# Nucleus step: the XF product's evacuation, the turned-block moves and the sync engine's loads and stores are rescheduled

A Trainium2 kernel in raw Bass, reviewed for correctness before it was run.

## The reference

~~~python
import numpy as np
import jax
import jax.numpy as jnp
def _softmax(x, axis=-1):
    return jax.nn.softmax(x, axis=axis)
def _gelu(x):
    return jax.nn.gelu(x, approximate=True)
def _silu(x):
    return jax.nn.silu(x)
def _sigmoid(x):
    return jax.nn.sigmoid(x)
def _layernorm(x, axis=-1, eps=1e-05):
    m = jnp.mean(x, axis=axis, keepdims=True)
    v = jnp.var(x, axis=axis, keepdims=True)
    return (x - m) / jnp.sqrt(v + eps)
def _scatter_add(tgt, idx, src, axis=0):
    return tgt.at[idx].add(src)
def _segment_sum(src, seg, n):
    return jax.ops.segment_sum(src, seg, n)
kernel_name = 'mk_adj_preln_d4_adj_r2_b6d3b1'
def setup_inputs(seed: int=0):
    np.random.seed(seed)
    _w = jnp.asarray
    def _rec_inputs():
        import jax
        import jax.numpy as jnp
        _gk = jax.random.key(seed)
        x = -0.0002928 + 1 * jax.random.normal(jax.random.fold_in(_gk, 1), (2048, 512), jnp.float32)
        _a = jax.random.bernoulli(jax.random.fold_in(_gk, 2), 0.00390625, (2048, 2048))
        _a = jnp.logical_or(_a, jnp.swapaxes(_a, -1, -2))
        _a = jnp.logical_or(_a, jnp.eye(2048, dtype=bool))
        _af = _a.astype(jnp.float32)
        adj = _af
        return (x, adj)
    x, adj = _rec_inputs()
    def _L0_gnn_setup():
        import jax, jax.numpy as jnp
        import numpy as np
        N = 2048
        D_IN = 512
        H = 16
        DH = D_IN // H
        ALPHA = 0.2
        MASK_VAL = -65500.0
        key = jax.random.key(seed)
        ks = jax.random.split(key, 7)
        x = jax.random.normal(ks[0], (N, D_IN), dtype=jnp.float32)
        adj = jax.random.randint(ks[1], (N, N), 0, 2).astype(jnp.float32)
        s = 1.0 / np.sqrt(D_IN)
        W_seq = jax.random.normal(ks[2], (D_IN, D_IN), dtype=jnp.float32) * s
        a1 = jax.random.normal(ks[3], (DH,), dtype=jnp.float32) / np.sqrt(DH)
        a2 = jax.random.normal(ks[4], (DH,), dtype=jnp.float32) / np.sqrt(DH)
        W_out = jax.random.normal(ks[5], (D_IN, D_IN), dtype=jnp.float32) * s
        b_out = jax.random.normal(ks[6], (D_IN,), dtype=jnp.float32) * 0.01
        return {'x': x, 'adj': adj, 'W_seq': W_seq, 'a1': a1, 'a2': a2, 'W_out': W_out, 'b_out': b_out}
    _L0_gnn_all = _L0_gnn_setup()
    _L0_gnn_in = {k: v for k, v in _L0_gnn_all.items() if k in ('W_seq', 'a1', 'a2', 'W_out', 'b_out')}
    del _L0_gnn_all
    def _L1_gnn_setup():
        import jax, jax.numpy as jnp
        import numpy as np
        D_IN, D_ATTN, STEPS = (512, 64, 2)
        P_TOP, TAU, LN_EPS = (0.9, 1.0, 1e-05)
        N = 2048
        def _xavier(key, shape):
            fan_in, fan_out = (shape[0], shape[1])
            lim = jnp.sqrt(6.0 / (fan_in + fan_out))
            return jax.random.uniform(key, shape, jnp.float32, -lim, lim)
        def _adj_from_feats(Xa, W1, W2, W3):
            Q = Xa @ W1
            K = Xa @ W3
            logits = Q @ W2 @ K.T / TAU
            n = logits.shape[1]
            order = jnp.argsort(-logits, axis=1)
            vals = jnp.take_along_axis(logits, order, axis=1)
            probs = jax.nn.softmax(vals, axis=1)
            csum = jnp.cumsum(probs, axis=1)
            k_i = jnp.sum(csum < P_TOP, axis=1) + 1
            keep = jnp.arange(n)[None, :] < k_i[:, None]
            masked_sorted = jnp.where(keep, vals, -jnp.inf)
            rows = jnp.arange(n)[:, None]
            masked = jnp.full_like(logits, -jnp.inf).at[rows, order].set(masked_sorted)
            return jax.nn.softmax(masked, axis=1)
        key = jax.random.key(seed)
        ks = jax.random.split(key, 12)
        X = jax.random.normal(ks[0], (N, D_IN), jnp.float32)
        S = jax.random.uniform(ks[1], (N, N), jnp.float32)
        W1 = _xavier(ks[2], (D_IN, D_ATTN))
        W3 = _xavier(ks[3], (D_IN, D_ATTN))
        W2 = _xavier(ks[4], (D_ATTN, D_ATTN))
        U1_0 = _xavier(ks[5], (D_IN, D_IN))
        U1_1 = _xavier(ks[6], (D_IN, D_IN))
        U2_0 = _xavier(ks[7], (D_IN, D_IN))
        U2_1 = _xavier(ks[8], (D_IN, D_IN))
        gamma = jnp.ones((D_IN,), jnp.float32)
        beta = jnp.zeros((D_IN,), jnp.float32)
        return {'X': X, 'S': S, 'W1': W1, 'W2': W2, 'W3': W3, 'U1_0': U1_0, 'U1_1': U1_1, 'U2_0': U2_0, 'U2_1': U2_1, 'gamma': gamma, 'beta': beta}
    _L1_gnn_all = _L1_gnn_setup()
    _L1_gnn_in = {k: v for k, v in _L1_gnn_all.items() if k in ('W1', 'W2', 'W3', 'U1_0', 'U1_1', 'U2_0', 'U2_1', 'gamma', 'beta')}
    del _L1_gnn_all
    def _L2_gnn_setup():
        import jax, jax.numpy as jnp
        import numpy as np
        import math
        SENT_DIM = 512
        N_SENT = 2048
        key = jax.random.key(seed)
        ks = jax.random.split(key, 8)
        D = SENT_DIM
        s = 1.0 / math.sqrt(D)
        return {'sent_embed': jax.random.normal(ks[0], (N_SENT, D), dtype=jnp.float32), 'adj_tensor': jax.random.randint(ks[1], (N_SENT, N_SENT), 0, 2).astype(jnp.float32), 'W_q': jax.random.uniform(ks[2], (D, D), jnp.float32, -s, s), 'b_q': jax.random.uniform(ks[3], (D,), jnp.float32, -s, s), 'W_k': jax.random.uniform(ks[4], (D, D), jnp.float32, -s, s), 'b_k': jax.random.uniform(ks[5], (D,), jnp.float32, -s, s), 'W_v': jax.random.uniform(ks[6], (D, D), jnp.float32, -s, s), 'b_v': jax.random.uniform(ks[7], (D,), jnp.float32, -s, s)}
    _L2_gnn_all = _L2_gnn_setup()
    _L2_gnn_in = {k: v for k, v in _L2_gnn_all.items() if k in ('W_q', 'b_q', 'W_k', 'b_k', 'W_v', 'b_v')}
    del _L2_gnn_all
    def _L3_gnn_setup():
        import jax, jax.numpy as jnp
        import numpy as np
        ALPHA = 0.2
        NEG = -9000000000000000.0
        N, NFEAT, NHID, NHEADS = (2048, 512, 64, 8)
        EMB = NHID * NHEADS
        key = jax.random.key(seed)
        ks = jax.random.split(key, 16)
        x = jax.random.normal(ks[0], (N, NFEAT), dtype=jnp.float32)
        adj = (jax.random.uniform(ks[1], (N, N)) < 0.01).astype(jnp.float32)
        adj = jnp.maximum(adj, jnp.eye(N, dtype=jnp.float32))
        s = 0.05
        W = jax.random.normal(ks[2], (NHEADS, NFEAT, NHID), dtype=jnp.float32) * s
        a1 = jax.random.normal(ks[3], (NHEADS, NHID), dtype=jnp.float32) * s
        a2 = jax.random.normal(ks[4], (NHEADS, NHID), dtype=jnp.float32) * s
        W1 = jax.random.normal(ks[5], (EMB // 2, EMB), dtype=jnp.float32) * s
        b1 = jnp.zeros((EMB // 2,), dtype=jnp.float32)
        W2 = jax.random.normal(ks[6], (NFEAT // 4, EMB // 2), dtype=jnp.float32) * s
        b2 = jnp.zeros((NFEAT // 4,), dtype=jnp.float32)
        W3 = jax.random.normal(ks[7], (NFEAT // 2, NFEAT // 4), dtype=jnp.float32) * s
        b3 = jnp.zeros((NFEAT // 2,), dtype=jnp.float32)
        W4 = jax.random.normal(ks[8], (NFEAT, NFEAT // 2), dtype=jnp.float32) * s
        b4 = jnp.zeros((NFEAT,), dtype=jnp.float32)
        return {'x': x, 'adj': adj, 'W': W, 'a1': a1, 'a2': a2, 'W1': W1, 'b1': b1, 'W2': W2, 'b2': b2, 'W3': W3, 'b3': b3, 'W4': W4, 'b4': b4}
    _L3_gnn_all = _L3_gnn_setup()
    _L3_gnn_in = {k: v for k, v in _L3_gnn_all.items() if k in ('W', 'a1', 'a2', 'W1', 'b1', 'W2', 'b2', 'W3', 'b3', 'W4', 'b4')}
    del _L3_gnn_all
    return {'x': x, 'adj': adj, 'L0_gnn_W_seq': _L0_gnn_in['W_seq'], 'L0_gnn_a1': _L0_gnn_in['a1'], 'L0_gnn_a2': _L0_gnn_in['a2'], 'L0_gnn_W_out': _L0_gnn_in['W_out'], 'L0_gnn_b_out': _L0_gnn_in['b_out'], 'L1_gnn_W1': _L1_gnn_in['W1'], 'L1_gnn_W2': _L1_gnn_in['W2'], 'L1_gnn_W3': _L1_gnn_in['W3'], 'L1_gnn_U1_0': _L1_gnn_in['U1_0'], 'L1_gnn_U1_1': _L1_gnn_in['U1_1'], 'L1_gnn_U2_0': _L1_gnn_in['U2_0'], 'L1_gnn_U2_1': _L1_gnn_in['U2_1'], 'L1_gnn_gamma': _L1_gnn_in['gamma'], 'L1_gnn_beta': _L1_gnn_in['beta'], 'L2_gnn_W_q': _L2_gnn_in['W_q'], 'L2_gnn_b_q': _L2_gnn_in['b_q'], 'L2_gnn_W_k': _L2_gnn_in['W_k'], 'L2_gnn_b_k': _L2_gnn_in['b_k'], 'L2_gnn_W_v': _L2_gnn_in['W_v'], 'L2_gnn_b_v': _L2_gnn_in['b_v'], 'L3_gnn_W': _L3_gnn_in['W'], 'L3_gnn_a1': _L3_gnn_in['a1'], 'L3_gnn_a2': _L3_gnn_in['a2'], 'L3_gnn_W1': _L3_gnn_in['W1'], 'L3_gnn_b1': _L3_gnn_in['b1'], 'L3_gnn_W2': _L3_gnn_in['W2'], 'L3_gnn_b2': _L3_gnn_in['b2'], 'L3_gnn_W3': _L3_gnn_in['W3'], 'L3_gnn_b3': _L3_gnn_in['b3'], 'L3_gnn_W4': _L3_gnn_in['W4'], 'L3_gnn_b4': _L3_gnn_in['b4']}
def reference(x, adj, L0_gnn_W_seq, L0_gnn_a1, L0_gnn_a2, L0_gnn_W_out, L0_gnn_b_out, L1_gnn_W1, L1_gnn_W2, L1_gnn_W3, L1_gnn_U1_0, L1_gnn_U1_1, L1_gnn_U2_0, L1_gnn_U2_1, L1_gnn_gamma, L1_gnn_beta, L2_gnn_W_q, L2_gnn_b_q, L2_gnn_W_k, L2_gnn_b_k, L2_gnn_W_v, L2_gnn_b_v, L3_gnn_W, L3_gnn_a1, L3_gnn_a2, L3_gnn_W1, L3_gnn_b1, L3_gnn_W2, L3_gnn_b2, L3_gnn_W3, L3_gnn_b3, L3_gnn_W4, L3_gnn_b4):
    import jax
    import jax.numpy as jnp
    def _L0_gnn_ref(x, adj, W_seq, a1, a2, W_out, b_out):
        import jax, jax.numpy as jnp
        import numpy as np
        N = 2048
        D_IN = 512
        H = 16
        DH = D_IN // H
        ALPHA = 0.2
        MASK_VAL = -65500.0
        seq = (x @ W_seq).reshape(N, H, DH)
        score1 = jnp.einsum('nhd,d->hn', seq, a1)
        score2 = jnp.einsum('nhd,d->hn', seq, a2)
        scores = score1[:, :, None] + score2[:, None, :]
        scores = jax.nn.leaky_relu(scores, negative_slope=ALPHA)
        scores = scores + (1.0 - adj)[None, :, :] * MASK_VAL
        attn = jax.nn.softmax(scores, axis=-1)
        hidden = jnp.einsum('hij,jhd->ihd', attn, seq).reshape(N, D_IN)
        hidden = hidden @ W_out + b_out
        return jax.nn.elu(hidden)
    def _L1_gnn_ref(X, S, W1, W2, W3, U1_0, U1_1, U2_0, U2_1, gamma, beta):
        import jax, jax.numpy as jnp
        import numpy as np
        D_IN, D_ATTN, STEPS = (512, 64, 2)
        P_TOP, TAU, LN_EPS = (0.9, 1.0, 1e-05)
        N = 2048
        def _xavier(key, shape):
            fan_in, fan_out = (shape[0], shape[1])
            lim = jnp.sqrt(6.0 / (fan_in + fan_out))
            return jax.random.uniform(key, shape, jnp.float32, -lim, lim)
        def _adj_from_feats(Xa, W1, W2, W3):
            Q = Xa @ W1
            K = Xa @ W3
            logits = Q @ W2 @ K.T / TAU
            n = logits.shape[1]
            order = jnp.argsort(-logits, axis=1)
            vals = jnp.take_along_axis(logits, order, axis=1)
            probs = jax.nn.softmax(vals, axis=1)
            csum = jnp.cumsum(probs, axis=1)
            k_i = jnp.sum(csum < P_TOP, axis=1) + 1
            keep = jnp.arange(n)[None, :] < k_i[:, None]
            masked_sorted = jnp.where(keep, vals, -jnp.inf)
            rows = jnp.arange(n)[:, None]
            masked = jnp.full_like(logits, -jnp.inf).at[rows, order].set(masked_sorted)
            return jax.nn.softmax(masked, axis=1)
        n = X.shape[0]
        S = S + jnp.eye(n, dtype=X.dtype)
        R = S / jnp.clip(S.sum(axis=1, keepdims=True), 1e-12)
        Z = jnp.zeros_like(X)
        Xf, Xa = (X, X)
        U1s, U2s = ((U1_0, U1_1), (U2_0, U2_1))
        for s in range(STEPS):
            A = _adj_from_feats(Xa, W1, W2, W3)
            Xf = R @ Xf
            Xa = A @ Xa
            Z = Z + (Xf @ U1s[s] + Xa @ U2s[s])
        Y = X + Z
        mu = Y.mean(axis=-1, keepdims=True)
        var = Y.var(axis=-1, keepdims=True)
        return (Y - mu) * jax.lax.rsqrt(var + LN_EPS) * gamma + beta
    def _L2_gnn_ref(sent_embed, adj_tensor, W_q, b_q, W_k, b_k, W_v, b_v):
        import jax, jax.numpy as jnp
        import numpy as np
        import math
        SENT_DIM = 512
        N_SENT = 2048
        q = sent_embed @ W_q.T + b_q
        k = sent_embed @ W_k.T + b_k
        v = sent_embed @ W_v.T + b_v
        scale = 1.0 / math.sqrt(sent_embed.shape[-1])
        z = scale * (q @ k.T)
        spare_z = z * adj_tensor
        spare_z = jnp.where(spare_z == 0.0, jnp.asarray(-10000.0, spare_z.dtype), spare_z)
        attn = jax.nn.softmax(spare_z, axis=1)
        out = attn @ v
        return jax.nn.relu(out)
    def _L3_gnn_ref(x, adj, W, a1, a2, W1, b1, W2, b2, W3, b3, W4, b4):
        import jax, jax.numpy as jnp
        import numpy as np
        ALPHA = 0.2
        NEG = -9000000000000000.0
        N, NFEAT, NHID, NHEADS = (2048, 512, 64, 8)
        EMB = NHID * NHEADS
        Wh = jnp.einsum('nf,hfd->hnd', x, W)
        e_src = jnp.einsum('hnd,hd->hn', Wh, a1)
        e_dst = jnp.einsum('hnd,hd->hn', Wh, a2)
        e = jax.nn.leaky_relu(e_src[:, :, None] + e_dst[:, None, :], ALPHA)
        e = jnp.where(adj[None] > 0, e, NEG)
        att = jax.nn.softmax(e, axis=-1)
        h = jnp.einsum('hnm,hmd->hnd', att, Wh)
        h = jax.nn.elu(h)
        enc = jnp.transpose(h, (1, 0, 2)).reshape(x.shape[0], -1)
        out = jax.nn.relu(enc @ W1.T + b1)
        out = jax.nn.relu(out @ W2.T + b2)
        out = jax.nn.relu(out @ W3.T + b3)
        out = out @ W4.T + b4
        return out
    h = jnp.maximum(_layernorm(x, axis=-1), 0.0)
    x = x + _L0_gnn_ref(h, adj, L0_gnn_W_seq, L0_gnn_a1, L0_gnn_a2, L0_gnn_W_out, L0_gnn_b_out)
    h = jnp.maximum(_layernorm(x, axis=-1), 0.0)
    x = x + _L1_gnn_ref(h, adj, L1_gnn_W1, L1_gnn_W2, L1_gnn_W3, L1_gnn_U1_0, L1_gnn_U1_1, L1_gnn_U2_0, L1_gnn_U2_1, L1_gnn_gamma, L1_gnn_beta)
    h = jnp.maximum(_layernorm(x, axis=-1), 0.0)
    x = x + _L2_gnn_ref(h, adj, L2_gnn_W_q, L2_gnn_b_q, L2_gnn_W_k, L2_gnn_b_k, L2_gnn_W_v, L2_gnn_b_v)
    h = jnp.maximum(_layernorm(x, axis=-1), 0.0)
    x = x + _L3_gnn_ref(h, adj, L3_gnn_W, L3_gnn_a1, L3_gnn_a2, L3_gnn_W1, L3_gnn_b1, L3_gnn_W2, L3_gnn_b2, L3_gnn_W3, L3_gnn_b3, L3_gnn_W4, L3_gnn_b4)
    return x
_drawn_inputs = setup_inputs
def setup_inputs(seed=0):
    import zlib
    import numpy as np
    out = dict(_drawn_inputs(seed))
    spreads = {'L1_gnn_gamma': (1.0, 0.2),
     'L1_gnn_beta': (0.0, 0.1),
     'L3_gnn_b1': (0.0, 0.8),
     'L3_gnn_b2': (0.0, 0.674),
     'L3_gnn_b3': (0.0, 0.268),
     'L3_gnn_b4': (0.0, 0.1)}
    factors = {'L0_gnn_b_out': 3.574,
     'L2_gnn_W_q': 8.0,
     'L2_gnn_b_q': 31.228,
     'L2_gnn_W_k': 8.0,
     'L2_gnn_b_k': 64.0,
     'L2_gnn_b_v': 5.32,
     'L3_gnn_a1': 64.0,
     'L3_gnn_a2': 24.955}
    for name, (base, spread) in spreads.items():
        noise = np.random.default_rng([zlib.crc32(name.encode()), seed]).standard_normal(out[name].shape)
        drawn = base * np.exp(spread * noise) if base else spread * noise
        out[name] = jnp.asarray(drawn.astype(out[name].dtype))
    for name, factor in factors.items():
        out[name] = (out[name] * factor).astype(out[name].dtype)
    return out
~~~

## The kernel before

This version passed the check below.

Parts that the change does not touch are left out, as marked.

~~~python
import concourse.bass as bass
from concourse import mybir
import math
from contextlib import ExitStack, contextmanager
F32 = mybir.dt.float32
BF16 = mybir.dt.bfloat16
ALU = mybir.AluOpType
ACT = mybir.ActivationFunctionType
AX = mybir.AxisListType
RMAX = bass.bass_isa.ReduceOp.max
P = 128
N = 2048
D = 512
T = N // P
KD = D // P
BANK = 512
LN_EPS = 1e-5
TOP_EXPONENT = 76.0
SLOPE = 0.2
TOP_P = 0.9
DEPTH = 9.94
HALVINGS = 16
V_COLS = 1536
S_COLS = N - V_COLS
NOTHING = -10000.0
# ... lines 26 to 33 left out
class Core:
    WORDS = 53000
    def __init__(self, nc, ctx):
        self.nc, self.ctx = nc, ctx
        self.sb = ctx.enter_context(nc.sbuf_tensor("arena", [P, self.WORDS], F32))
        self.ps = ctx.enter_context(nc.psum_tensor("banks", [P, 8 * BANK], F32))
        self.at = 0
    def take(self, words, at=None):
        if at is not None:
            self.at = at
        a = self.at
# ... lines 45 to 49 left out
    def sem(self, name):
        self.sems.append(self.stack.enter_context(self.nc.semaphore(name)))
# ... lines 52 to 106 left out
def front(core, m, tag, x_dram, weights, loads=(), project=None, evac_dve=None, evac_act=None, banks=6,
          natural=None, prepare=None, pool_first=None, prepare_pe=None, act_own=False, dve_own=True):
    nc = core.nc
    sem = lambda n: core.sem(f"{tag}_{n}")
    X = core.take(T * D, m.ring).rearrange("p (t d) -> p t d", t=T)
# ... lines 112 to 119 left out
    TC = T // 4
    with nc.Block() as block:
# ... lines 122 to 130 left out
        def _(dve):
# ... lines 132 to 137 left out
            nc.vector.tensor_scalar_add(m.var[:, :], m.mv[:, :, 1], LN_EPS).then_inc(stats, 1)
            if prepare is not None:
                dve.wait_ge(w_in, 16 * len(weights))
                prepare(nc, dve, own)
# ... lines 142 to 146 left out
            dve.sem_inc(ht_ready, 2)
            if evac_dve is not None:
                dve.sem_inc(dve_out, 2)
            with dve.Fori(0, T // 2) as p:
                for u in range(2):
                    dve.wait_ge(t_done, p * 2 + (u + 1 + 2))
                    dve.wait_ge(mm_done, p * 2 + (u + 1))
                    nc.vector.tensor_copy(hT[:, u], core.bank(u).rearrange("p (k n) -> p k n", k=KD)) \
                        .then_inc(ht_ready, 1)
                if evac_dve is not None:
                    for u in range(2):
                        dve.wait_ge(mm_done, p * 2 + (u + 1 + 2))
                        evac_dve(nc, p * 2 + u, u).then_inc(dve_out, 1)
        @block.scalar
        def _(act):
            act.wait_ge(stats, 1)
            nc.scalar.activation(m.std[:, :], m.var[:, :], ACT.Sqrt).then_inc(root, 1)
            act.wait_ge(norm, 1)
            if evac_act is not None:
                act.sem_inc(act_out, 2)
            def normalise(t, u, ahead):
                act.wait_ge(t_done, ahead + 1)
                if natural is not None:
                    act.wait_ge(nat_out, ahead + 1)
                nc.scalar.activation(hs[:, u], tile(X, t), ACT.Relu, bias=cols(m.nmr, t, 1),
                                     scale=cols(m.rstd, t, 1)).then_inc(h_ready, 1)
            with act.Fori(0, T // 2) as p:
                for u in range(2):
                    normalise(p * 2 + u, u, p * 2 + u)
                if evac_act is not None:
                    for u in range(2):
                        act.wait_ge(mm_done, p * 2 + (u + 1 + 2))
                        evac_act(nc, p * 2 + u, u).then_inc(act_out, 1)
        @block.tensor
        def _(pe):
            pe.wait_ge(w_in, 16 * len(weights))
            if prepare is not None:
                pe.wait_ge(prep, 1)
            pe.sem_inc(t_done, 2)
            pe.sem_inc(mm_done, 2)
            with pe.Fori(0, T // 2) as p:
# ... lines 188 to 194 left out
                for u in range(2):
                    pe.wait_ge(ht_ready, p * 2 + (u + 1 + 2))
                    if evac_dve is not None:
                        pe.wait_ge(dve_out, p * 2 + (u + 1))
                    if evac_act is not None:
                        pe.wait_ge(act_out, p * 2 + (u + 1))
                    project(nc, hT[:, u], u).then_inc(mm_done, 1)
        @block.gpsimd
        def _(pool):
            if pool_first is not None:
                pool_first(nc, pool)
            if natural is not None:
                pool.sem_inc(nat_out, 2)
                with pool.Fori(0, T // 2) as p:
# ... lines 209 to 216 left out
def graph_attention(core, m, tag, heads, x_dram, adjT, w_dram, a1_dram, a2_dram, c_dram, degree):
    nc = core.nc
    H, DH = heads, D // heads
    m.adj_loads += 1
    W = core.take(KD * D, m.w).rearrange("p (k d) -> p k d", k=KD)
# ... lines 222 to 224 left out
    V = core.take(T * D, m.big_c).rearrange("p (t d) -> p t d", t=T)
# ... lines 226 to 228 left out
    S = core.take(T * 2 * H, m.free).rearrange("p (t h) -> p t h", t=T)
    G, FF = (core.take(T * H).rearrange("p (t h) -> p t h", t=T) for _ in range(2))
# ... lines 231 to 294 left out
    Q = 32
    IB = N // BANK
# ... lines 297 to 308 left out
    def heads_in_pairs(eng, head):
        head(0, 0, False)
        with eng.Fori(0, H // 2 - 1) as p:
            head(p * 2 + 1, 1, True)
            head(p * 2 + 2, 0, True)
        head(H - 1, 1, True)
    with nc.Block() as block:
        @block.sync
# ... lines 317 to 395 left out
        def _(pe):
# ... lines 397 to 405 left out
            def head(h, par, before):
                def products(jt, v):
                    pe.wait_ge(prob_done, h * T + (jt + 3))
                    pe.wait_ge(v_ready, h * T + (jt + 1))
                    for b in range(nb):
                        for i in range(IB):
                            last = nc.tensor.matmul(sums(par, b)[i * Q:(i + 1) * Q, :], Vs[:, v, b * Q:(b + 1) * Q],
                                                    Pt[:, v, i * BANK:(i + 1) * BANK], start=False, stop=False,
                                                    skip_group_check=True)
                    last.then_inc(mm_done, 1)
                pe.wait_ge(fin_done, h + 1)
                for b in range(nb):
                    nc.tensor.matmul(sums(par, b), m.zeros[:, 0:P], m.zeros[:, :], start=True, stop=False,
                                     skip_group_check=True)
                for jt in range(4):
                    products(jt, jt % 2)
# ... lines 422 to 434 left out
def mix_out(core, m, tag, hid, x_dram, w_dram, b_dram, y_dram):
    nc = core.nc
    sem = lambda n: core.sem(f"{tag}_{n}")
    X = core.take(T * D, m.ring).rearrange("p (t d) -> p t d", t=T)
    hs = core.take(2 * D).rearrange("p (u d) -> p u d", u=2)
    hT = core.take(2 * D).rearrange("p (u k n) -> p u k n", u=2, k=KD)
    W = core.take(KD * D, m.w).rearrange("p (k d) -> p k d", k=KD)
# ... lines 442 to 456 left out
                sp.dma_start(rows(y_dram, t), tile(X, t)).then_inc(stored, 16)
            sp.wait_ge(stored, 16 * T + 32)
        @block.scalar
        def _(act):
            with act.Fori(0, T // 2) as p:
                for u in range(2):
                    act.wait_ge(t_done, p * 2 + (u + 1))
                    nc.scalar.activation(hs[:, u], tile(hid, p * 2 + u), ACT.Copy).then_inc(h_ready, 1)
                for u in range(2):
                    act.wait_ge(lo_ready, p * 2 + (u + 1))
                    nc.scalar.activation(ex[:, u], lo[:, u], ACT.Exp).then_inc(ex_ready, 1)
        @block.tensor
        def _(pe):
            pe.wait_ge(loaded, 48)
            pe.sem_inc(t_done, 2)
            pe.sem_inc(mm_done, 2)
            with pe.Fori(0, T // 2) as p:
                for u in range(2):
                    pe.wait_ge(h_ready, p * 2 + (u + 1))
                    pe.wait_ge(ht_ready, p * 2 + (u + 1))
                    for k in range(KD):
                        last = nc.tensor.transpose(core.bank(u)[:, k * P:(k + 1) * P],
                                                   hs[:, u, k * P:(k + 1) * P], m.ident[:, :])
                    last.then_inc(t_done, 1)
                for u in range(2):
                    pe.wait_ge(ht_ready, p * 2 + (u + 3))
                    pe.wait_ge(biased, p * 2 + (u + 1))
                    accumulate(nc, core.bank(2 + u), [(hT[:, u, k], W[:, k]) for k in range(KD)]).then_inc(mm_done, 1)
        @block.vector
        def _(dve):
            dve.sem_inc(ht_ready, 2)
            dve.sem_inc(biased, 2)
            dve.wait_ge(loaded, 48)
            with dve.Fori(0, T // 2) as p:
                for u in range(2):
                    dve.wait_ge(t_done, p * 2 + (u + 3))
                    dve.wait_ge(mm_done, p * 2 + (u + 1))
                    nc.vector.tensor_copy(hT[:, u], core.bank(u).rearrange("p (k n) -> p k n", k=KD)) \
                        .then_inc(ht_ready, 1)
                for u in range(2):
                    dve.wait_ge(mm_done, p * 2 + (u + 3))
                    nc.vector.tensor_tensor(yb[:, u], core.bank(2 + u), b[:, :], ALU.add).then_inc(biased, 1)
                    dve.wait_ge(biased, p * 2 + (u + 3))
                    nc.vector.tensor_scalar_min(lo[:, u], yb[:, u], 0.0).then_inc(lo_ready, 1)
                for u in range(2):
                    link = Chain(dve, vec, p * 2 + u)
                    dve.wait_ge(ex_ready, p * 2 + (u + 1))
                    link(nc.vector.scalar_tensor_tensor(o[:, u], yb[:, u], 0.0, ex[:, u], ALU.max, ALU.add))
                    nc.vector.scalar_tensor_tensor(tile(X, p * 2 + u), o[:, u], -1.0, tile(X, p * 2 + u),
                                                   ALU.add, ALU.add).then_inc(o_ready, 1)
def nucleus_front(core, m, x_dram, w1t_dram, w2_dram, w3_dram, h_dram):
    nc = core.nc
    A = W2N
    W3 = core.take(KD * A, m.w).rearrange("p (k a) -> p k a", k=KD)
    W12 = core.take(KD * A).rearrange("p (k a) -> p k a", k=KD)
    W1T, W2 = core.take(D), core.take(A)
    XA = core.take(T * D, m.big_b).rearrange("p (t d) -> p t d", t=T)
    KQ = core.take(2 * N, T * D).rearrange("p (s n) -> p s n", s=2)
    folded, stored = core.sem("nf_folded"), core.sem("nf_stored")
    def project(nc, hT, u):
        accumulate(nc, core.bank(2 + u)[0:A, 0:P], [(W3[:, k], hT[:, k]) for k in range(KD)])
        return accumulate(nc, core.bank(2 + u)[0:A, P:2 * P], [(W12[:, k], hT[:, k]) for k in range(KD)])
    def evac_dve(nc, t, u):
        return nc.vector.tensor_copy(KQ[0:A, :, bass.ds(t * P, P)],
                                     core.bank(2 + u)[0:A, 0:2 * P].rearrange("p (s n) -> p s n", s=2))
    fold_in = core.sem("nf_fold_loaded")
    with nc.Block() as block:
        @block.sync
        def _(sp):
            sp.dma_start(W1T[0:A, :], w1t_dram).then_inc(fold_in, 16)
            sp.dma_start(W2[0:A, :], w2_dram).then_inc(fold_in, 16)
        @block.tensor
        def _(pe):
            pe.wait_ge(fold_in, 32)
            for k in range(KD):
                last = nc.tensor.matmul(core.bank(6)[:, k * A:(k + 1) * A], W1T[0:A, k * P:(k + 1) * P], W2[0:A, :],
                                        start=True, stop=True)
            last.then_inc(folded, 1)
        @block.vector
        def _(dve):
            dve.wait_ge(folded, 1)
            nc.vector.tensor_copy(W12[:, :, :], core.bank(6)[:, 0:KD * A].rearrange("p (k a) -> p k a", k=KD))
    front(core, m, "nf", x_dram, [(W3[:, :, :], w3_dram)], project=project, evac_dve=evac_dve, natural=XA)
    with nc.Block() as block:
        @block.sync
        def _(sp):
            sp.dma_start(h_dram.rearrange("t p d -> p t d"), XA[:, :, :]).then_inc(stored, 16)
            sp.wait_ge(stored, 16)
    return XA, KQ, W3, W12
def tiles_ahead(eng, before, at):
    before(0, 0)
    with eng.Fori(0, T // 2 - 1) as p:
        before(p * 2 + 1, 1)
        at(p * 2, 0)
        before(p * 2 + 2, 0)
        at(p * 2 + 1, 1)
    before(T - 1, 1)
    at(T - 2, 0)
    at(T - 1, 1)
def nucleus_step(core, m, tag, XA, XF, KQ, adjT, xa_out, xf_out):
    nc = core.nc
    sem = lambda n: core.sem(f"{tag}_{n}")
    E = core.take(2 * N, m.ring).rearrange("p (u n) -> p u n", u=2)
    b = core.take(2 * N).rearrange("p (u n) -> p u n", u=2)
    A = core.take(N)
    AT = core.take(N).rearrange("p (t n) -> p t n", t=T)
    C = core.take(N + 4, m.big_c)
    adj = core.take(N).rearrange("p (t n) -> p t n", t=T)
    xas, xfs = core.take(D), core.take(D)
    ramp = core.take(S_COLS).bitcast(BF16).rearrange("p (u n) -> p u n", u=2)
    sign = core.take(S_COLS).bitcast(BF16).rearrange("p (u n) -> p u n", u=2)
    qs = core.take(P, m.free)
    small = core.take(32)
    mx, nmax, Z1, Z2, rest, goal, mid, got, r, s, q, above, rS = (small[:, 2 * n:2 * n + 2] for n in range(13))
    aim, low, high, all_, left, S = (small[:, n:n + 1] for n in range(26, 32))
    q_ready, l_done, max_done, nmax_ready, e_ready = (sem(n) for n in ("q", "logits", "max", "minus_max", "exp"))
    adj_in, r_done, a_ready, t_done, t_moved = (sem(n) for n in ("adj", "r_product", "nucleus", "turned", "turned_moved"))
    m_done, s_done, xa_ready, xa_stored, rs_ready = (sem(n) for n in ("a_product", "searched", "xa", "xa_stored", "a_sum"))
    xf_moved, xf_chain, xf_ready, xf_stored, vec = (sem(n) for n in ("xf_moved", "xf_sum", "xf", "xf_stored", "v_chain"))
    mid_ready, got_ready, acc_ready, ends_ready, gp = (sem(n) for n in (
        "mid", "v_sum", "s_sums", "interval", "g_chain"))
    G = 4
    NG = T // G
    lbank, rbank, mbank = core.bank(0, 4), core.bank(7), core.bank(6)
    HALF = HALVINGS // 2
    TURNS = {True: (1, 3, 11, 13), False: (0, 1, 6, 7)}
    ratio = lambda h: math.exp(DEPTH / 2 ** (h + 2))
    SLACK = 4e-6
    first_mid = lambda i: i * (2 * HALF + 1) + HALF + 2
    first_sum = lambda i: i * (2 * HALF) + HALF
    def rounds(eng, body):
        for i in range(2):
            body(i, i)
        with eng.Fori(0, (T - 4) // 2) as p:
            body(p * 2 + 2, 0)
            body(p * 2 + 3, 1)
        for i in range(T - 2, T):
            body(i, i % 2)
    fixed = lambda i, n: type(i) is int and i == n
    beyond = lambda i, n: type(i) is int and i >= n
    def halvings(i, u):
        for h in range(HALF):
            if fixed(i, T - 1):
                yield u, HALF + h, h
            else:
                yield u, HALF + h, 2 * h
                yield 1 - u, h, 2 * h + 1
    def halving_mid(i, n):
        return first_mid(i) + (n if fixed(i, T - 1) else n - 1)
    with nc.Block() as block:
        @block.sync
        def _(sp):
            def load(i, u):
                sp.wait_ge(r_done, i + 1)
                sp.dma_start(adj[:, :, :], adjT[:, :, bass.ds(i * P, P)].rearrange("t p n -> p t n")) \
                    .then_inc(adj_in, 16)
            def store(i, u):
                sp.wait_ge(xf_ready, i + 1)
                sp.dma_start(rows(xf_out, i), xfs[:, :]).then_inc(xf_stored, 16)
                sp.wait_ge(xa_ready, i + 2)
                sp.dma_start(rows(xa_out, i), xas[:, :]).then_inc(xa_stored, 16)
            sp.sem_inc(xf_stored, 16)
            sp.sem_inc(xa_stored, 16)
            tiles_ahead(sp, load, store)
            sp.wait_ge(xf_stored, 16 * (T + 1))
            sp.wait_ge(xa_stored, 16 * (T + 1))
        @block.tensor
        def _(pe):
            def logits(i):
                pe.wait_ge(q_ready, i + 1)
                if not fixed(i, 0):
                    pe.wait_ge(e_ready, i * 2)
                for c in range(N // BANK):
                    last = nc.tensor.matmul(core.bank(c), qs[0:W2N, :], KQ[0:W2N, 0, c * BANK:(c + 1) * BANK],
                                            start=True, stop=True)
                last.then_inc(l_done, 1)
            def r_product(i):
                pe.wait_ge(adj_in, i * 16 + 16)
                pe.wait_ge(xf_moved, i + 1)
                accumulate(nc, rbank, [(adj[:, jt], XF[:, jt]) for jt in range(T)]).then_inc(r_done, 1)
            def turn(i, groups):
                pe.wait_ge(a_ready, i + 1)
                for g in groups:
                    pe.wait_ge(t_moved, i * NG + (g + 1))
                    for c in range(G):
                        last = nc.tensor.transpose(core.bank(4 + g % 2)[:, c * P:(c + 1) * P],
                                                   A[:, (g * G + c) * P:(g * G + c + 1) * P], m.ident[:, :])
                    last.then_inc(t_done, 1)
            def a_product(i):
                pe.wait_ge(t_moved, i * NG + (NG + 2))
                pe.wait_ge(xa_ready, i + 1)
                accumulate(nc, mbank, [(AT[:, jt], XA[:, jt]) for jt in range(T)]).then_inc(m_done, 1)
            def body(i, u):
                if not beyond(i, T - 2):
                    logits(i + 2)
                if not fixed(i, 0):
                    turn(i - 1, range(NG // 2))
                r_product(i)
                if not fixed(i, 0):
                    turn(i - 1, range(NG // 2, NG))
                    a_product(i - 1)
            pe.sem_inc(l_done, 1)
            pe.sem_inc(r_done, 1)
            pe.sem_inc(m_done, 1)
            pe.sem_inc(t_done, 1)
            logits(0)
            logits(1)
            rounds(pe, body)
            turn(T - 1, range(NG))
            a_product(T - 1)
        @block.scalar
        def _(act):
            def query(i):
                act.wait_ge(l_done, i + 1)
                nc.scalar.activation(qs[0:W2N, :], KQ[0:W2N, 1, bass.ds(i * P, P)], ACT.Copy).then_inc(q_ready, 1)
            def exps(i, u):
                act.wait_ge(s_done, i + 1)
                act.wait_ge(nmax_ready, i + 1)
                for part, Z in ((slice(0, V_COLS), Z1), (slice(V_COLS, N), Z2)):
                    nc.scalar.activation(E[:, u, part], lbank[:, part], ACT.Exp, bias=nmax[:, u:u + 1],
                                         accum_out=Z[:, u:u + 1]).then_inc(e_ready, 1)
            def sums(u, mids):
                act.wait_ge(mid_ready, mids)
                for func, out, total in ((ACT.Relu, ramp, r), (ACT.Sign, sign, s)):
                    nc.scalar.activation(out[:, u, :], E[:, u, V_COLS:N], func, bias=mid[:, u:u + 1], scale=-1.0,
                                         accum_out=total[:, u:u + 1]).then_inc(acc_ready, 1)
            def move_xf(i):
                act.wait_ge(r_done, i + 2)
                act.wait_ge(xf_stored, i * 16 + 16)
                nc.scalar.activation(xfs[:, :], rbank, ACT.Copy).then_inc(xf_moved, 1)
            def move_turned(i, g):
                act.wait_ge(m_done, i + 1)
                act.wait_ge(t_done, i * NG + (g + 2))
                nc.scalar.activation(AT[:, g * G:(g + 1) * G, :],
                                     core.bank(4 + g % 2).rearrange("p (c n) -> p c n", c=G), ACT.Copy) \
                    .then_inc(t_moved, 1)
            def move_xa(i, u):
                act.wait_ge(m_done, i + 2)
                act.wait_ge(rs_ready, i + 1)
                act.wait_ge(xa_stored, i * 16 + 16)
                nc.scalar.activation(xas[:, :], mbank, ACT.Copy, scale=rS[:, u:u + 1]).then_inc(xa_ready, 1)
            def body(i, u):
                if not beyond(i, T - 2):
                    query(i + 2)
                many = not fixed(i, T - 1)
                for slot, h, n in halvings(i, u):
                    sums(slot, halving_mid(i, n))
                    if not fixed(i, 0) and n in TURNS[many]:
                        move_turned(i - 1, TURNS[many].index(n))
                    if n == 5 and not fixed(i, 0) and not fixed(i, 1):
                        move_xa(i - 2, u)
                if not beyond(i, T - 2):
                    exps(i + 2, u)
                move_xf(i)
            act.sem_inc(t_moved, 2)
            act.sem_inc(xf_moved, 1)
            act.sem_inc(xa_ready, 1)
            query(0)
            query(1)
            exps(0, 0)
            for h in range(HALF):
                sums(0, h + 1)
            exps(1, 1)
            rounds(act, body)
            move_xa(T - 2, T % 2)
            for g in range(NG):
                move_turned(T - 1, g)
            move_xa(T - 1, (T - 1) % 2)
        @block.gpsimd
        def _(pool):
            def start(i, u):
                c = slice(u, u + 1)
                pool.wait_ge(e_ready, i * 2 + 2)
                nc.gpsimd.tensor_tensor(goal[:, c], Z1[:, c], Z2[:, c], ALU.add).then_inc(gp, 1)
                pool.wait_ge(gp, 1)
                nc.gpsimd.tensor_scalar(mid[:, c], goal[:, c], 0.0, math.exp(-DEPTH / 2), ALU.mult, ALU.add) \
                    .then_inc(gp, 1)
                pool.wait_ge(gp, 2)
                nc.gpsimd.tensor_scalar(goal[:, c], goal[:, c], TOP_P, None, ALU.mult).then_inc(gp, 1)
                pool.wait_ge(gp, 3)
                nc.gpsimd.tensor_tensor(rest[:, c], goal[:, c], Z2[:, c], ALU.subtract).then_inc(mid_ready, 1)
                pool.sem_clear(gp)
            def move_mid(u, h, sums):
                c = slice(u, u + 1)
                up, down = ratio(h), 1 / ratio(h)
                pool.wait_ge(acc_ready, sums * 2)
                pool.wait_ge(got_ready, sums)
                nc.gpsimd.tensor_tensor(above[:, c], r[:, c], got[:, c], ALU.add).then_inc(gp, 1)
                nc.gpsimd.tensor_scalar(q[:, c], s[:, c], float(S_COLS), mid[:, c], ALU.add, ALU.mult).then_inc(gp, 1)
                pool.wait_ge(gp, 2)
                nc.gpsimd.tensor_scalar(q[:, c], q[:, c], -0.5, above[:, c], ALU.mult, ALU.add).then_inc(gp, 1)
                pool.wait_ge(gp, 3)
                nc.gpsimd.tensor_scalar(q[:, c], q[:, c], rest[:, c], up - down, ALU.is_ge, ALU.mult).then_inc(gp, 1)
                pool.wait_ge(gp, 4)
                nc.gpsimd.tensor_scalar(mid[:, c], q[:, c], down, mid[:, c], ALU.add, ALU.mult).then_inc(mid_ready, 1)
                pool.sem_clear(gp)
            def round_(i, u):
                for slot, h, n in halvings(i, u):
                    move_mid(slot, h, first_sum(i) + (n + 1))
                if not fixed(i, 0):
                    xf_sum(i - 1)
                if not beyond(i, T - 2):
                    pool.wait_ge(ends_ready, i * 2 + 2)
                    start(i + 2, u)
                elif fixed(i, T - 2):
                    pool.sem_inc(mid_ready, 1)
            def xf_sum(i):
                pool.wait_ge(xf_moved, i + 2)
                nc.gpsimd.tensor_tensor(xfs[:, :], xfs[:, :], tile(XF, i), ALU.add).then_inc(xf_chain, 1)
                pool.wait_ge(xf_chain, i + 1)
                nc.gpsimd.tensor_tensor(xfs[:, :], xfs[:, :], cols(m.rdeg, i, 1).broadcast_to([P, D]), ALU.mult) \
                    .then_inc(xf_ready, 1)
            start(0, 0)
            for h in range(HALF):
                move_mid(0, h, h + 1)
            start(1, 1)
            rounds(pool, round_)
            xf_sum(T - 1)
        @block.vector
        def _(dve):
            PER = 8
            def rowmax(i, u):
                dve.wait_ge(l_done, i + 2)
                nc.vector.tensor_reduce(mx[:, u:u + 1], lbank, AX.X, ALU.max).then_inc(max_done, 1)
                dve.wait_ge(max_done, i + 1)
                nc.vector.tensor_scalar(nmax[:, u:u + 1], mx[:, u:u + 1], -1.0, None, ALU.mult).then_inc(nmax_ready, 1)
            def summed(u, mids):
                dve.wait_ge(mid_ready, mids)
                nc.vector.scalar_tensor_tensor(b[:, u, 0:V_COLS], E[:, u, 0:V_COLS], mid[:, u:u + 1],
                                               E[:, u, 0:V_COLS], ALU.is_gt, ALU.mult, accum_out=got[:, u:u + 1]) \
                    .then_inc(got_ready, 1)
            def nucleus(i, u, mids):
                link = Chain(dve, vec, i * PER)
                end, c = ratio(HALVINGS - 1), slice(u, u + 1)
                dve.wait_ge(mid_ready, mids)
                nc.vector.tensor_scalar(high, mid[:, c], end * (1 + SLACK), None, ALU.mult).then_inc(ends_ready, 1)
                nc.vector.tensor_copy(aim, goal[:, c]).then_inc(ends_ready, 1)
                link(nc.vector.tensor_scalar(low, mid[:, c], (1 - SLACK) / end, None, ALU.mult))
                dve.wait_ge(t_done, i * NG + 1)
                link(nc.vector.scalar_tensor_tensor(A[:, :], E[:, u, :], low, E[:, u, :], ALU.is_gt, ALU.mult,
                                                    accum_out=all_))
                dve.sem_inc(s_done, 1)
                dve.wait_ge(ends_ready, i * 2 + 2)
                link(nc.vector.scalar_tensor_tensor(b[:, u, :], A[:, :], high, A[:, :], ALU.is_le, ALU.mult,
                                                    accum_out=left))
                link(nc.vector.tensor_tensor(C[:, 0:1], all_, left, ALU.subtract))
                link(nc.vector.tensor_tensor_scan(C[:, 1:N + 1], b[:, u, :], b[:, u, :], C[:, 0:1], ALU.add, ALU.max))
                link(nc.vector.scalar_tensor_tensor(b[:, u, :], C[:, 0:N], aim, b[:, u, :], ALU.is_ge, ALU.mult))
                link(nc.vector.scalar_tensor_tensor(A[:, :], b[:, u, :], -1.0, A[:, :], ALU.mult, ALU.add, accum_out=S))
                dve.sem_inc(a_ready, 1)
                if not fixed(i, 0):
                    dve.wait_ge(xa_ready, i)
                link(nc.vector.reciprocal(rS[:, c], S))
                dve.sem_inc(rs_ready, 1)
                assert link.k == PER, link.k
            def body(i, u):
                for slot, h, n in halvings(i, u):
                    summed(slot, halving_mid(i, n))
                    if n == 7 and not beyond(i, T - 2):
                        rowmax(i + 2, u)
                nucleus(i, u, first_mid(i) + (HALF if fixed(i, T - 1) else 2 * HALF - 1))
            dve.sem_inc(s_done, 2)
            rowmax(0, 0)
            rowmax(1, 1)
            for h in range(HALF):
                summed(0, h + 1)
            rounds(dve, body)
def nucleus_sum(core, m, tag, xa_dram, xf_dram, y_dram, u1_dram, u2_dram, W3, W12, y_out):
    nc = core.nc
    sem = lambda n: core.sem(f"{tag}_{n}")
    again = y_out is not None
    XA = core.take(T * D, m.big_b).rearrange("p (t d) -> p t d", t=T)
    XF = core.take(T * D, 0).rearrange("p (t d) -> p t d", t=T)
    KQ = core.take(2 * N).rearrange("p (s n) -> p s n", s=2)
    Y = core.take(T * D, m.ring).rearrange("p (t d) -> p t d", t=T)
    hs = core.take(4 * D).rearrange("p (u d) -> p u d", u=4)
    U = core.take(2 * KD * D, m.big_c).rearrange("p (s k d) -> p s k d", s=2, k=KD)
    hT = core.take(4 * D).rearrange("p (u k n) -> p u k n", u=4, k=KD)
    loaded, y_in = sem("loaded"), sem("y_loaded")
    h_ready, t_done, ht_ready, mm_done, y_ready, stored = (sem(n) for n in ("h", "turned", "hT", "products", "y", "stored"))
    with nc.Block() as block:
        @block.sync
        def _(sp):
            for dst, src in ((U[:, 0], u1_dram), (U[:, 1], u2_dram), (XF[:, :, :], xf_dram.rearrange("t p d -> p t d")),
                             (XA[:, :, :], xa_dram.rearrange("t p d -> p t d"))):
                sp.dma_start(dst, src).then_inc(loaded, 16)
            sp.dma_start(Y[:, :, :], y_dram.rearrange("t p d -> p t d")).then_inc(y_in, 16)
            if again:
                with sp.Fori(0, T) as t:
                    sp.wait_ge(y_ready, t + 3)
# ... lines 847 to 899 left out
def nucleus_out(core, m, Y, x_dram, gamma_dram, beta_dram, out_dram):
    nc = core.nc
    sem = lambda n: core.sem(f"no_{n}")
    X = core.take(T * D, m.big_b).rearrange("p (t d) -> p t d", t=T)
# ... lines 904 to 944 left out
def dot_attention(core, m, x_dram, adj_dram, weights, biases, x_out):
    nc = core.nc
    sem = lambda n: core.sem(f"dot_{n}")
    W = [core.take(KD * D, n * KD * D).rearrange("p (k d) -> p k d", k=KD) for n in range(3)]
    kT = core.take(T * D, T * D).rearrange("p (k n) -> p k n", k=KD)
    qT = core.take(T * D, m.big_b).rearrange("p (k n) -> p k n", k=KD)
    V = core.take(T * D, m.big_c).rearrange("p (t d) -> p t d", t=T)
# ... lines 952 to 967 left out
    AT = core.take(N).rearrange("p (t n) -> p t n", t=T)
# ... lines 969 to 973 left out
    G, NG = 4, T // 4
    SCALE = 1.0 / float(D) ** 0.5
# ... lines 976 to 980 left out
    with nc.Block() as block:
        @block.sync
        def _(sp):
            def load(i, u):
                sp.wait_ge(o_ready, i + 1)
                sp.dma_start(adj[:, u], rows(adj_dram, i)).then_inc(adj_in[u], 16)
                sp.dma_start(xt[:, u], rows(x_dram, i)).then_inc(x_in[u], 16)
            def store(i, u):
                sp.wait_ge(o_ready, i + 3)
                sp.dma_start(rows(x_out, i), xt[:, u]).then_inc(stored, 16)
                sp.wait_ge(stored, i * 16 + 16)
            load(0, 0)
            load(1, 1)
            with sp.Fori(0, T // 2 - 1) as p:
                for u in range(2):
                    store(p * 2 + u, u)
                    load(p * 2 + (u + 2), u)
            store(T - 2, 0)
            store(T - 1, 1)
        @block.tensor
        def _(pe):
# ... lines 1002 to 1020 left out
            pe.sem_inc(t_done, 1)
            tiles_ahead(pe, logits, product)
        @block.scalar
        def _(act):
# ... lines 1025 to 1027 left out
            def exps(i, u):
                if not (type(i) is int and i == T - 1):
                    query(i + 1)
                act.wait_ge(max_ready, i + 1)
# ... lines 1032 to 1051 left out
        def _(dve):
            PER = 4
            def mask(i, u):
                link = Chain(dve, vec, i * PER)
                dve.wait_ge(l_done, i + 2)
                dve.wait_ge(e_ready, i) if not (type(i) is int and i == 0) else None
                dve.wait_ge(adj_in[u], (i - u) * 8 + 16)
                nc.vector.scalar_tensor_tensor(s[:, :], lbank, SCALE, adj[:, u], ALU.mult, ALU.mult).then_inc(l_read, 1)
# ... lines 1060 to 1087 left out
def mlp_out(core, m, hid, x_dram, w, b, out_dram):
    nc = core.nc
    sem = lambda n: core.sem(f"mlp_{n}")
    X = core.take(T * D, m.ring).rearrange("p (t d) -> p t d", t=T)
# ... lines 1092 to 1204 left out
def graph_layers_kernel(nc, io):
    with ExitStack() as ctx:
        core = Core(nc, ctx)
        m = layout(core)
        m.adj_loaded, m.adj_loads = ctx.enter_context(nc.semaphore("adjacency_loaded")), 0
        dram = lambda name, shape=(T, P, D): nc.dram_tensor(name, list(shape), F32, kind="Internal").ap()
# ... lines 1211 to 1215 left out
        with core.layer():
            setup(core, m)
            hid = graph_attention(core, m, "gat0", 16, tiles(io["x"]), adjT, chunks(io["L0_W"]),
                                  io["L0_a1"], io["L0_a2"], dram("c0", (16, N)), True)
            mix_out(core, m, "mix0", hid, tiles(io["x"]), chunks(io["L0_W_out"]), io["L0_b_out"], x1)
        with core.layer():
            XA, KQ, W3, W12 = nucleus_front(core, m, x1, io["L1_W1T"], io["L1_W2"], chunks(io["L1_W3"]), y0)
            nucleus_step(core, m, "n0", XA, XA, KQ, adjT, xa1, xf1)
            XA, XF, KQ, _ = nucleus_sum(core, m, "s0", xa1, xf1, y0, chunks(io["L1_U1_0"]), chunks(io["L1_U2_0"]),
                                        W3, W12, y1)
            nucleus_step(core, m, "n1", XA, XF, KQ, adjT, xa2, xf2)
            _, _, _, Y = nucleus_sum(core, m, "s1", xa2, xf2, y1, chunks(io["L1_U1_1"]), chunks(io["L1_U2_1"]),
# ... lines 1228 to 1231 left out
        with core.layer():
            hid = graph_attention(core, m, "gat3", 8, x3, adjT, chunks(io["L3_W"]), io["L3_a1"], io["L3_a2"],
                                  dram("c3", (8, N)), False)
            mlp_out(core, m, hid, x3, [chunks(io[f"L3_W{n}T"]) for n in range(1, 5)],
                    [io[f"L3_b{n}"] for n in range(1, 5)], tiles(io["out"]))
def kernel(**inputs):
# ... lines 1238 to 1243 left out
    arrays = {
        "x": a["x"], "adj": a["adj"], "adjT": a["adj"].T,
        "L0_W": a["L0_gnn_W_seq"], "L0_a1": wide(np.tile(a["L0_gnn_a1"], 16)), "L0_a2": wide(np.tile(a["L0_gnn_a2"], 16)),
# ... lines 1247 to 1256 left out
    }
    nc = bacc.Bacc("TRN2", target_bir_lowering=False, num_devices=1)
    io = {}
    for name, v in arrays.items():
        arrays[name] = v = np.ascontiguousarray(v)
        io[name] = nc.dram_tensor(name, v.shape, mybir.dt.from_np(v.dtype), kind="ExternalInput").ap()
    io["out"] = nc.dram_tensor("out", (N, D), F32, kind="ExternalOutput").ap()
# ... lines 1264 to 1267 left out
~~~

## The change

The change re-times the side work that ScalarE does between the sums of the nucleus search. The copy of the R product out of PSUM moves from the end of a round to an early slot of the next round, and the copies of the transposed attention blocks get new slots, so that ScalarE waits less on TensorE. The sync engine's queue is rebuilt on the same round structure as the compute engines: in each round it stores an old XA tile, loads the next adjacency columns and stores the previous XF tile. Each tile is still loaded and stored once, with the same semaphores as before.

~~~diff
--- before.py
+++ after.py
@@ -578,9 +578,9 @@
     G = 4
     NG = T // G
     lbank, rbank, mbank = core.bank(0, 4), core.bank(7), core.bank(6)
     HALF = HALVINGS // 2
-    TURNS = {True: (1, 3, 11, 13), False: (0, 1, 6, 7)}
+    TURNS = {True: (2, 3, 10, 11), False: (0, 2, 5, 6)}
     ratio = lambda h: math.exp(DEPTH / 2 ** (h + 2))
     SLACK = 4e-6
     first_mid = lambda i: i * (2 * HALF + 1) + HALF + 2
     first_sum = lambda i: i * (2 * HALF) + HALF
@@ -605,20 +605,32 @@
         return first_mid(i) + (n if fixed(i, T - 1) else n - 1)
     with nc.Block() as block:
         @block.sync
         def _(sp):
-            def load(i, u):
+            def load(i):
                 sp.wait_ge(r_done, i + 1)
                 sp.dma_start(adj[:, :, :], adjT[:, :, bass.ds(i * P, P)].rearrange("t p n -> p t n")) \
                     .then_inc(adj_in, 16)
-            def store(i, u):
+            def store_xf(i):
                 sp.wait_ge(xf_ready, i + 1)
                 sp.dma_start(rows(xf_out, i), xfs[:, :]).then_inc(xf_stored, 16)
+            def store_xa(i):
                 sp.wait_ge(xa_ready, i + 2)
                 sp.dma_start(rows(xa_out, i), xas[:, :]).then_inc(xa_stored, 16)
+            def body(i, u):
+                if not fixed(i, 0) and not fixed(i, 1):
+                    store_xa(i - 2)
+                if not fixed(i, T - 1):
+                    load(i + 1)
+                if not fixed(i, 0):
+                    store_xf(i - 1)
             sp.sem_inc(xf_stored, 16)
             sp.sem_inc(xa_stored, 16)
-            tiles_ahead(sp, load, store)
+            load(0)
+            rounds(sp, body)
+            store_xf(T - 1)
+            store_xa(T - 2)
+            store_xa(T - 1)
             sp.wait_ge(xf_stored, 16 * (T + 1))
             sp.wait_ge(xa_stored, 16 * (T + 1))
         @block.tensor
         def _(pe):
@@ -702,13 +714,14 @@
                 for slot, h, n in halvings(i, u):
                     sums(slot, halving_mid(i, n))
                     if not fixed(i, 0) and n in TURNS[many]:
                         move_turned(i - 1, TURNS[many].index(n))
+                    if n == 1 and not fixed(i, 0):
+                        move_xf(i - 1)
                     if n == 5 and not fixed(i, 0) and not fixed(i, 1):
                         move_xa(i - 2, u)
                 if not beyond(i, T - 2):
                     exps(i + 2, u)
-                move_xf(i)
             act.sem_inc(t_moved, 2)
             act.sem_inc(xf_moved, 1)
             act.sem_inc(xa_ready, 1)
             query(0)
@@ -717,8 +730,9 @@
             for h in range(HALF):
                 sums(0, h + 1)
             exps(1, 1)
             rounds(act, body)
+            move_xf(T - 1)
             move_xa(T - 2, T % 2)
             for g in range(NG):
                 move_turned(T - 1, g)
             move_xa(T - 1, (T - 1) % 2)
~~~

## The check

The check is the build for the chip, then a run in the instruction-level simulator with its race detector on. The run must end, and the outputs must be finite and agree with the reference within bounds. The ways it can end:

A. it passes
B. a data race: two accesses to the same memory (SBUF, PSUM or DRAM) that nothing orders, a PSUM bank conflict among them
C. a semaphore race: a wait that different increments can meet, or an increment or clear that is not ordered with a wait and can change what the wait sees
D. deadlock or hang: instructions wait on each other for ever, whether the build finds the cycle, the simulator stops, or the run times out
E. NaN or inf turns up in an output or on the way
F. wrong values: finite, but they differ from the reference by more than the check allows
G. a read of memory that was never written or still holds another tile's data, or an access out of bounds
H. the build refuses the kernel: no space, an operand or instruction that the hardware rules do not allow, or a check of the builder such as low-precision accumulation
I. the chip stops the program with an error

## The review, before the run

T = 16, so rounds are 0, 1, a loop of i = 2..13, then 14 and 15. The riskiest part is deadlock, because both the ScalarE order and the SP order change.

**Trip counts.**
- `move_xf(i - 1)` at `n == 1` covers 0..14 in rounds 1..15. Slot 1 also exists in the short last round, where n is 0..7. `move_xf(T - 1)` follows the rounds, giving 16 calls.
- SP runs `load(0)`, then `load(i + 1)` for i = 0..14, giving 16.
- `store_xf` covers 0..14 in rounds and 15 after. `store_xa` covers 0..13 in rounds 2..15, then 14 and 15.
- The final waits of 16·17 match the initial 16 plus 16 stores.

**rbank (bank 7).** `r_product(i)` waits `xf_moved >= i+1`. The semaphore starts at 1 and `move_xf(j)` brings it to j+2, so the wait means `move_xf(i-1)` is done. `move_xf(i-1)` waits `r_done >= i+1`, which `r_product(i-1)` reached in the previous PE round. Safe.

**xfs.** `move_xf(i-1)` waits `xf_stored >= 16i`, meaning `store_xf(i-2)` has landed. That store sits in SP round i-1 and needs `xf_sum(i-2)` at the end of Pool round i-1, which needs `move_xf(i-2)` from ScalarE round i-1. Everything points backwards. At most one XF store is in flight.

**adj.** `load(i+1)` waits `r_done >= i+2`, so `r_product(i)` has finished reading. `r_product(i+1)` waits `adj_in >= 16(i+2)`. One load is in flight, so no other increment can meet the count.

**xas and mbank.** `store_xa(i-2)` waits `xa_ready >= i`, reached by `move_xa(i-2)` at slot 5 of ScalarE round i. `move_xa(i-2)` waits `xa_stored >= 16(i-1)`, which `store_xa(i-3)` gave in SP round i-1. `a_product(i-1)` still waits `xa_ready >= i`.

**AT and banks 4, 5.** The new `TURNS` tuples are increasing with four entries each, so `.index(n)` gives groups 0..3 in order. `turn(i-1, 2)` needs `t_moved` from group 0, moved at slot 2 (slot 0 in the last round). PE runs turns 0 and 1, then `r_product(i)`, then turns 2 and 3. Before the last round ScalarE runs `move_xf`, groups 0 and 1, `move_xa`, then groups 2 and 3. The orders agree.

**Least trusted place: the last round on ScalarE with SP in front of it.** With slots (0, 2, 5, 6), group 2 is moved at slot 5 before `move_xa(T-3)`. Group 2 needs `turn(T-2, 2)`, which sits behind `r_product(15)`, which needs `load(15)`. SP round 15 begins with `store_xa(13)`, which waits for that same `move_xa(13)`. A load placed behind that store would close a cycle. But `load(15)` is issued in SP round 14, behind only `store_xa(12)`, and `move_xa(12)` belongs to ScalarE round 14. `move_xf(14)` is at slot 1, before group 2, and needs `store_xf(13)` from SP round 14. There is no cycle.

**Tail.** `move_xf(15)` needs `r_done` 17 and `store_xf(14)`, which follows only `store_xa(13)`. `store_xf(15)` then waits for `xf_sum(15)`. `move_xa(14)` needs `store_xa(13)`, and `move_xa(15)` needs `store_xa(14)`. All are reachable.

**Search path.** `exps(i+2)` waits `s_done`, which follows `nucleus(i)`, which waits `t_done >= 4i+1`. That needs `turn(i-1, 3)`, whose predecessors (group 1 moved, `r_product(i)`) come from earlier slots of the same ScalarE round or from earlier SP rounds. The waits of `sums`, `move_mid` and `summed` are untouched.

**Dynamic indices.** In the loop `i - 2` runs from 0 and `i + 1` reaches 14, so both are in bounds. Pool and ScalarE already use `i - 1` and `i - 2` as loop expressions. No shape, dtype, allocation or arithmetic changes.

Chances: A 0.93, B 0.015, C 0.01, D 0.025, E 0.002, F 0.008, G 0.003, H 0.005, I 0.002.

Forecast: A.

## The result

The version passed the check.

## An earlier try

An earlier version of this change deadlocked:

~~~text
DeadlockException: Deadlock detected!
simulate(): machine quiescent with 10 timeline(s) still parked — deadlock:
  core 0 I-2589: parked on SemWait { wait: SyncWait { sync_type: semaphore, id: 181, ant_name: Some("n0_xa"), wait_mode: sem_ge_reg, wait_value: None, wait_reg: Some("SP_tmp_2574") }, receive_overhead_ns: 0 }
  core 0 I-2964: parked on SemWait { wait: SyncWait { sync_type: semaphore, id: 174, ant_name: Some("n0_adj"), wait_mode: sem_ge_imm, wait_value: Some(256), wait_reg: None }, receive_overhead_ns: 12 }
  core 0 I-3592: parked on SemWait { wait: SyncWait { sync_type: semaphore, id: 177, ant_name: Some("n0_turned"), wait_mode: sem_ge_imm, wait_value: Some(60), wait_reg: None }, receive_overhead_ns: 8 }
  core 0 I-3595: parked on DeviceAcquire { device: Engine { engine: Activation, component: WAIT_STAGE }, role: OTHER, parts: DeviceParts { mask: 65535, mode: 0 } }
  core 0 I-4936: parked on SemWait { wait: SyncWait { sync_type: semaphore, id: 191, ant_name: Some("n0_s_sums"), wait_mode: sem_ge_imm, wait_value: Some(510), wait_reg: None }, receive_overhead_ns: 8 }
[cut]
~~~

From that version to this one:

~~~diff
--- before.py
+++ after.py
@@ -600,30 +600,42 @@
                 yield u, HALF + h, h
             else:
                 yield u, HALF + h, 2 * h
                 yield 1 - u, h, 2 * h + 1
     def halving_mid(i, n):
         return first_mid(i) + (n if fixed(i, T - 1) else n - 1)
     with nc.Block() as block:
         @block.sync
         def _(sp):
-            def load(i, u):
+            def load(i):
                 sp.wait_ge(r_done, i + 1)
                 sp.dma_start(adj[:, :, :], adjT[:, :, bass.ds(i * P, P)].rearrange("t p n -> p t n")) \
                     .then_inc(adj_in, 16)
-            def store(i, u):
+            def store_xf(i):
                 sp.wait_ge(xf_ready, i + 1)
                 sp.dma_start(rows(xf_out, i), xfs[:, :]).then_inc(xf_stored, 16)
+            def store_xa(i):
                 sp.wait_ge(xa_ready, i + 2)
                 sp.dma_start(rows(xa_out, i), xas[:, :]).then_inc(xa_stored, 16)
+            def body(i, u):
+                if not fixed(i, 0) and not fixed(i, 1):
+                    store_xa(i - 2)
+                if not fixed(i, T - 1):
+                    load(i + 1)
+                if not fixed(i, 0):
+                    store_xf(i - 1)
             sp.sem_inc(xf_stored, 16)
             sp.sem_inc(xa_stored, 16)
-            tiles_ahead(sp, load, store)
+            load(0)
+            rounds(sp, body)
+            store_xf(T - 1)
+            store_xa(T - 2)
+            store_xa(T - 1)
             sp.wait_ge(xf_stored, 16 * (T + 1))
             sp.wait_ge(xa_stored, 16 * (T + 1))
         @block.tensor
         def _(pe):
             def logits(i):
                 pe.wait_ge(q_ready, i + 1)
                 if not fixed(i, 0):
                     pe.wait_ge(e_ready, i * 2)
                 for c in range(N // BANK):
~~~

## Which parts matter

Each of these was run through the same check:

- the change without its part at lines 582 to 582 (from `TURNS = {True: (1, 3, 11, 13), False: (0, 1, 6, 7)}`) of the kernel before: passed the check

## Why

T is 16, so the rounds are 0, 1, the loop's 2..13, then 14 and 15. The change leaves the arithmetic alone. What it puts at risk is the order in which in-order engines reach their waits.

**The last adjacency load decides it.** In round 15 ScalarE uses the second tuple of `TURNS = {True: (2, 3, 10, 11), False: (0, 2, 5, 6)}`. Group 2 is therefore moved at slot 5. In `body` the `move_turned` line stands above `if n == 5 ...: move_xa(i - 2, u)`, so `move_turned(14, 2)` comes before `move_xa(13)`. `turn(14, 2)` on PE stands behind `r_product(15)`, and that needs `load(15)`.

In the earlier try SP still ran `tiles_ahead(sp, load, store)`. Its loop's last trip is load 13, store 12, load 14, store 13. `load(15)` follows, and store 13 contains the wait for `move_xa(13)`. The cycle is then:
- ScalarE sits in `move_turned(14, 2)`, ahead of `move_xa(13)`, and waits for `turn(14, 2)`.
- PE sits in `r_product(15)`, ahead of that turn, and waits for `load(15)`.
- SP sits in store 13, ahead of `load(15)`, and waits for `move_xa(13)`.

The printed values fit. `n0_turned` at 60 is 14·4 + 2 + 2. `n0_adj` at 256 is 15·16 + 16. `n0_s_sums` at 510 is twice 255, and `first_sum(15) + n + 1` is 255 at n = 6, the slot after the one where ScalarE stopped. SP's threshold is in a register and not printed. PE waits for 256, so load 14 had landed and SP was past store 12, which leaves store 13 in that loop.

**What the final version does.** SP round 14 runs `store_xa(12)`, then `load(15)`, then `store_xf(13)`. `move_xa(12)` is at slot 5 of ScalarE round 14, ahead of group 2 at slot 10. So `load(15)` waits for nothing that ScalarE does in round 15. The earlier try differs from this version only in the SP order, so that order cures the deadlock.

The old tuple `(0, 1, 6, 7)` put group 2 after `move_xa`, which is why the kernel before could live with the old SP order. The final version with that `TURNS` line put back also passed, so the SP order does not need the new slots.

**rbank and xfs.** `r_product(i)` waits `pe.wait_ge(xf_moved, i + 1)`, and `xf_moved` starts at 1, so `move_xf(i-1)` has emptied the bank. `move_xf(i-1)` waits `xf_stored` at 16·i, so store i-2 has landed before `xfs` is overwritten. Without `move_xf(T - 1)` after the rounds, `xf_sum(T - 1)` would wait for an `xf_moved` of 17 that never comes (not run).

**adj and xas.** `load(i + 1)` waits `r_done` at i + 2, so the product that reads the old columns has finished. `store_xa(i - 2)` waits `xa_ready` at i, and `move_xa` waits for the store before it. Each semaphore has one DMA in flight, so no later transfer can fill an earlier count.

**Not settled.** The new slots with the old SP order and the old place of `move_xf` were not run; by the code the same cycle closes. The move of `move_xf` was never run by itself. No times are shown, so whether the schedule is faster is open.

## On a chip

The cycle and its cure follow from the order of waits in the code, so they do not depend on simulated timing. The counts on `adj_in`, `xf_stored` and `xa_stored` stay safe on a chip because each semaphore has one DMA in flight, the condition that the Trainium skill's "DMA: Bandwidth & Descriptors" asks for. Nothing shown includes a run on a chip.

## The review in hindsight

The forecast was right, and the step that decided it is under the least trusted place: "A load placed behind that store would close a cycle. But `load(15)` is issued in SP round 14, behind only `store_xa(12)`".

The earlier try is exactly that case. There `load(15)` stood behind store 13, and the run stopped with PE at `n0_adj` 256 and ScalarE at `n0_turned` 60. The review found it by treating the short last round separately and by noting that at slot 5 `move_turned` is written above `move_xa`.

The checks of `rbank`, `xfs`, `adj` and the tail hold when the counts are redone. No real flaw was found.

## What to carry to other kernels

When work on one in-order engine moves to another slot, check the queues of the engines that feed it too, the sync engine's loads and stores included. A load queued behind a store inherits everything that store waits for. Trace the short or peeled last round separately: here the cycle closed only there, through two calls in one slot whose order in the source decided it.
